# A change to a kernel

A Trainium2 kernel in raw Bass. Each change is traced through the code before it is run; then its result is given, and at the end why.

## The inputs

From the reference program:

~~~python
kernel_name = 'mk_prb_d1_jaxref_r4_0970cb'
_drawn_inputs = setup_inputs
def setup_inputs(seed: int=0):
    np.random.seed(seed)
    _w = jnp.asarray
    def _L0_attn_setup():
        import jax, jax.numpy as jnp
        import numpy as np
        B, L, D = (2, 512, 256)
        H, HD = (16, 64)
        LD = 64
        key = jax.random.key(seed)
        ks = jax.random.split(key, 6)
        s = lambda fan_in: 1.0 / np.sqrt(fan_in)
        x_bld = jax.random.normal(ks[0], (B, L, D), dtype=jnp.float32)
        Wq = jax.random.normal(ks[1], (D, H, HD), dtype=jnp.float32) * s(D)
        Wkv_down = jax.random.normal(ks[2], (D, LD), dtype=jnp.float32) * s(D)
        Wk_up = jax.random.normal(ks[3], (LD, H, HD), dtype=jnp.float32) * s(LD)
        Wv_up = jax.random.normal(ks[4], (LD, H, HD), dtype=jnp.float32) * s(LD)
        Wout = jax.random.normal(ks[5], (H, HD, D), dtype=jnp.float32) * s(H * HD)
        return {'x_bld': x_bld, 'Wq': Wq, 'Wkv_down': Wkv_down, 'Wk_up': Wk_up, 'Wv_up': Wv_up, 'Wout': Wout}
    _L0_attn_in = _L0_attn_setup()
    def _L0_ffn_setup():
        import jax, jax.numpy as jnp
        import numpy as np
        D_MODEL = 256
        key = jax.random.key(seed)
        k_x, k_w, k_a1, k_a2 = jax.random.split(key, 4)
        x = jax.random.normal(k_x, (4, 512, D_MODEL), dtype=jnp.float32)
        weight = jax.random.normal(k_w, (D_MODEL, D_MODEL), dtype=jnp.float32) * 0.02
        aux_weight1 = jax.random.normal(k_a1, (D_MODEL, D_MODEL), dtype=jnp.float32) * 0.02
        aux_weight2 = jax.random.normal(k_a2, (D_MODEL, D_MODEL), dtype=jnp.float32) * 0.02
        bias = jnp.zeros((D_MODEL,), dtype=jnp.float32)
        return {'x': x, 'weight': weight, 'aux_weight1': aux_weight1, 'aux_weight2': aux_weight2, 'bias': bias}
    _L0_ffn_in = _L0_ffn_setup()
    _d = {'L0_attn_x_bld': _L0_attn_in['x_bld'], 'L0_attn_Wq': _L0_attn_in['Wq'], 'L0_attn_Wkv_down': _L0_attn_in['Wkv_down'], 'L0_attn_Wk_up': _L0_attn_in['Wk_up'], 'L0_attn_Wv_up': _L0_attn_in['Wv_up'], 'L0_attn_Wout': _L0_attn_in['Wout'], 'L0_ffn_weight': _L0_ffn_in['weight'], 'L0_ffn_aux_weight1': _L0_ffn_in['aux_weight1'], 'L0_ffn_aux_weight2': _L0_ffn_in['aux_weight2'], 'L0_ffn_bias': _L0_ffn_in['bias']}
    _x0 = _d['L0_attn_x_bld']
    _d['L0_attn_x_bld'] = jax.random.normal(jax.random.fold_in(jax.random.key(seed), 1), (8, 1024, 256), dtype=_x0.dtype)
    del _x0
    return _d
def setup_inputs(seed=0):
    import zlib
    import numpy as np
    out = dict(_drawn_inputs(seed))
    spreads = {'L0_ffn_bias': (0.0, 0.1)}
    factors = {}
    for name, (base, spread) in spreads.items():
        noise = np.random.default_rng([zlib.crc32(name.encode()), seed]).standard_normal(out[name].shape)
        drawn = base * np.exp(spread * noise) if base else spread * noise
        out[name] = jnp.asarray(drawn.astype(out[name].dtype))
    for name, factor in factors.items():
        out[name] = (out[name] * factor).astype(out[name].dtype)
    return out
~~~

## The kernel

This version passes the check below. Parts that the changes do not touch are left out, as marked.

~~~python
from contextlib import ExitStack
import concourse.bass as bass
from concourse import mybir
ALU = mybir.AluOpType
ACT = mybir.ActivationFunctionType
AX = mybir.AxisListType
F32 = mybir.dt.float32
F32R = mybir.dt.float32r
P = 128
BANK = 512
LATENT = 64
HEADS, HD = 16, 64
OCTET = 8
OCTETS = HEADS // OCTET
PAIRS = OCTET // 2
MAX_BANKS = 3
LOWEST = -3.0e38
# ... lines 18 to 20 left out
BLOCKS = 8
SEGMENTS = 2 * OCTETS
UNITS = 4 * SEGMENTS
STEPS = OCTETS * BLOCKS * (BLOCKS + 1) // 2
SEG_STEPS = STEPS // SEGMENTS
AHEAD = 2
LAG = 2
ST_BANKS, PT_SLOTS, Y_SLOTS, SUM_SLOTS = 2, 4, 3, 3
# ... lines 29 to 31 left out
    return 0 if block in SEGMENT_BLOCKS[0] else 1
# ... lines 33 to 39 left out
def max_chunks(unit):
    keys = (block_of(unit) + 1) * P
    cuts = [(0, min(keys, BANK))] + ([(BANK, keys - BANK)] if keys > BANK else [])
    return [(unit, h, k0, w) for h in range(OCTET) for k0, w in cuts]
# ... lines 44 to 46 left out
def body_plan(batches):
# ... lines 48 to 51 left out
    for b in range(batches):
# ... lines 53 to 62 left out
        at = b * STEPS + 2 * SEG_STEPS
# ... lines 64 to 74 left out
    for u in range(batches * UNITS):
        last = first_step(u) + block_of(u)
# ... lines 77 to 83 left out
    for t, slot in enumerate(slots):
# ... lines 85 to 95 left out
        others = [item for item in due[t] if item[0] not in ("MT", "R", "F", "O")]
        st = [[("ST", (t, *step_of[t], g))] if t < n_steps else [] for g in range(2)]
        pv = [("PV", (t - LAG, *step_of[t - LAG]))] if LAG <= t < n_steps + LAG else []
        work = first[t] + st[0] + p1[0] + st[1] + others + p1[1] + pv + sum(p1[2:], [])
        n_chunks = len(chunks)
        on_pe = [k for k, item in enumerate(work) if item[0] not in OFF_PE]
        for k, item in enumerate(work):
            slot.append(item)
            if k in on_pe:
                done = on_pe.index(k) + 1
                while len(chunks) > (len(on_pe) - done) * n_chunks / len(on_pe):
                    slot.append(chunks.pop(0))
# ... lines 108 to 124 stand in the diff
    def __init__(self, plan):
        self.at = {}
        n = {}
        for kind, key in plan:
            group = "P0" if kind in P0_ITEMS else "P1" if kind in P1_ITEMS else kind
            for name in {group, kind}:
                self.at[name, kind, key] = n.get(name, 0)
                n[name] = n.get(name, 0) + 1
    def has(self, kind, key):
        return (kind, kind, key) in self.at
    def of(self, kind, key):
        return self.at[kind, kind, key]
    def p0(self, kind, key):
        return self.at["P0", kind, key]
    def p1(self, kind, key):
        return self.at["P1", kind, key]
def build(nc, x, Wq, Wkv_down, Wk_up, Wv_up, Wout, weight, aux1, aux2, bias, out):
    B, L, D = x.shape
    C = D // P
    IN_BODY = 2
# ... lines 145 to 147 left out
    with ctx:
        def sb(name, shape, dt=F32):
            return ctx.enter_context(nc.sbuf_tensor(name, shape, dt))
        names = []
        def sem(name):
            names.append(ctx.enter_context(nc.semaphore(name)))
            return names[-1]
# ... lines 155 to 157 left out
        k_ones = [sb(f"k_ones{i}", [LATENT + 1, L], F32R) for i in range(2)]
# ... lines 159 to 161 left out
        x_in = sb("x_in", [P, BLOCKS, D])
        xn = sb("xn", [P, BLOCKS, D])
        acc = sb("acc", [P, BLOCKS, D])
        xT_hi = sb("xT_hi", [P, C, L], F32R)
        xT_lo = sb("xT_lo", [P, C, L], F32R)
        y = sb("y", [P, Y_SLOTS, BANK])
        norm = sb("norm", [P, Y_SLOTS, BANK])
        wqk_hi = sb("wqk_hi", [P, C, HEADS * LATENT], F32R)
        wqk_lo = sb("wqk_lo", [P, C, HEADS * LATENT], F32R)
        wvo = sb("wvo", [P, HEADS // 2, D])
        wff_hi = sb("wff_hi", [P, C, D], F32R)
        wff_lo = sb("wff_lo", [P, C, D], F32R)
        wkv_hi = sb("wkv_hi", [P, C, 2 * LATENT], F32R)
        wkv_lo = sb("wkv_lo", [P, C, 2 * LATENT], F32R)
        bias_all = sb("bias_all", [P, D])
        ident = sb("ident", [P, P])
        ident_f = sb("ident_f", [P, LATENT])
        ident2 = sb("ident2", [P, LATENT], F32R)
        ones = sb("ones", [P, LATENT])
        causal = sb("causal", [P, L])
        maxima = sb("maxima", [P, 4, OCTET])
        maxima0 = sb("maxima0", [P, 4, OCTET])
        neg_rows = sb("neg_rows", [OCTET, 4, P], F32R)
        ff = sb("ff", [P, 4, D])
        stats = sb("stats", [P, BLOCKS, 6])
        mean_var = sb("mean_var", [P, BLOCKS, 2])
        ln = sb("ln", [P, 5, BLOCKS])
# ... lines 189 to 199 stand in the diff
        sqrt_done = sem("sqrt_done")
        xn_ready = sem("xn_ready")
        p0_full = sem("p0_full")
        p0_hi = sem("p0_hi")
        p0_free = sem("p0_free")
        q_twice = [sem(f"q_twice{j}") for j in range(PAIRS)]
        max_full = sem("max_full")
        max_free = sem("max_free")
        max_joined = sem("max_joined")
        row_ready = sem("row_ready")
        row_placed = [sem(f"row_placed{i}") for i in range(4)]
        st_full = sem("st_full")
        exp_done = sem("exp_done")
        pool_done = sem("pool_done")
        pv_done = sem("pv_done")
        y_copied = sem("y_copied")
        p1_full = sem("p1_full")
        p1_free = sem("p1_free")
        recip_done = sem("recip_done")
        y_normal = sem("y_normal")
        tanh_done = sem("tanh_done")
        ff_added = sem("ff_added")
        stored = [sem(f"stored{s}") for s in range(2)]
        wq_in = probs[:, 0:2, :].rearrange("p a n -> p (a n)").rearrange("p (c n) -> p c n", c=C)
        wqT = probs[:, 2:4, :].rearrange("p a n -> p (a n)").rearrange("p (j d) -> p j d", d=D)
        wk_in, wv_in = p_sum[0:LATENT, 0, :], p_sum[0:LATENT, 1, :]
        acc_flat = acc[:, :, :].rearrange("p a n -> p (a n)")
        wkT = acc_flat[:, 0:512].rearrange("p (j n) -> p j n", n=LATENT)
# ... lines 228 to 394 stand in the diff
                for c in chunks:
                    for n, (a, b) in enumerate(((0, 0), (0, 1), (1, 0))):
                        last = nc.tensor.matmul(dst, weights(a, c), moving(b, c),
                                                start=(c == 0 and n == 0),
# ... lines 399 to 410 stand in the diff
                    seg, par = unit // 4 % 2, unit // UNITS % 2
                    blk = slice(kb * P, (kb + 1) * P)
                    if g == 0 and s == 0 and count.has("MT", unit):
                        n = count.of("MT", unit)
                        pe.wait_ge(row_placed[n % 4], 16 * (n // 4 + 1))
# ... lines 416 to 418 left out
                    bank = st_bank[n % ST_BANKS]
                    nc.tensor.matmul(bank, k_hilo[par][:, blk],
# ... lines 421 to 425 left out
                elif kind == "PV":
                    t, unit, s = key
                    par = unit // UNITS % 2
                    for g in range(2):
# ... lines 430 to 435 left out
                        last = nc.tensor.matmul(y_bank[g * LATENT:(g + 1) * LATENT, :],
# ... lines 437 to 461 left out
                elif kind == "R":
# ... lines 463 to 465 left out
                    for g in range(2):
                        part = slice(g * BANK, (g + 1) * BANK)
                        src = (probs[:, last_step % PT_SLOTS, part] if block_of(key) == 0
                               else p_sum[:, key % SUM_SLOTS, part])
                        last = nc.tensor.matmul(p1_bank[g * LATENT:(g + 1) * LATENT, :], ones[:, :],
                                                src, start=True, stop=True)
                    last.then_inc(p1_full, 1)
                    n_p1 += 1
                elif kind in ("O0", "O"):
# ... lines 475 to 477 left out
                    for j in (0, 1) if kind == "O0" else (2, 3):
                        last = nc.tensor.matmul(p1_bank[:, 0:D], norm[:, key % Y_SLOTS, j * P:(j + 1) * P],
# ... lines 480 to 484 left out
                elif kind == "F":
                    p1_ready()
                    tok = slice(key[1] * P, (key[1] + 1) * P)
                    three_passes(p1_bank[:, 0:D], lambda a, c: (xT_hi, xT_lo)[a][:, c, tok],
                                 lambda b, c: (wff_hi, wff_lo)[b][:, c, :]).then_inc(p1_full, 1)
                    n_p1 += 1
                elif kind == "T":
                    p0_ready()
                    b, c, half = key
                    pe.wait_ge(xn_ready, count.of("LN3", b) + 1)
                    for k in range(4):
                        last = nc.tensor.transpose(p0_bank[:, k * P:(k + 1) * P],
                                                   xn[:, 4 * half + k, c * P:(c + 1) * P],
                                                   ident[:, :])
                    last.then_inc(p0_full, 1)
                    n_p0 += 1
                elif kind in ("K0", "K"):
                    if kind == "K0":
                        p0_ready()
                    tok = slice(key[1] * HALF, (key[1] + 1) * HALF)
                    last = three_passes(p0_bank, lambda a, c: (wkv_hi, wkv_lo)[a][:, c, :],
                                        lambda b, c: (xT_hi, xT_lo)[b][:, c, tok],
                                        chunks=[0 if kind == "K0" else 1])
                    if kind == "K":
                        last.then_inc(p0_full, 1)
                        n_p0 += 1
                elif kind == "KN":
                    p0_ready()
                    for kb in range(BLOCKS):
                        last = nc.tensor.matmul(p0_bank[:, kb * LATENT:(kb + 1) * LATENT],
                                                k_hilo[key % 2][:, kb * P:(kb + 1) * P],
# ... lines 516 to 523 stand in the diff
                    last = three_passes(p0_bank, lambda a, c: (wqk_hi, wqk_lo)[a][:, c, at:at + P],
                                        lambda b, c: x_blocks((xT_hi, xT_lo)[b], c, seg),
                                        chunks=[0 if kind == "Q0" else 1])
                    if kind == "Q":
                        last.then_inc(p0_full, 1)
                        n_p0 += 1
                if kind == "MAX":
                    n_max_of[key[0]] = n_max
        n_max_of = {}
# ... lines 533 to 541 stand in the diff
            for kind, key in plan:
                if kind == "ST":
                    t, unit, s, g = key
                    old = t - PT_SLOTS
                    act.wait_ge(st_full, 2 * t + g + 1)
                    if g == 0 and old >= 0:
# ... lines 548 to 550 left out
                        if diagonal and block_of(old_unit) == 0:
                            act.wait_ge(p1_full, count.p1("R", old_unit) + 1)
# ... lines 553 to 559 left out
                elif kind == "PV" and key[2] == block_of(key[1]):
# ... lines 561 to 564 left out
                    nc.scalar.activation(y[:, unit % Y_SLOTS, :], y_bank, ACT.Copy).then_inc(y_copied, 1)
                elif kind == "MT":
                    act.wait_ge(p1_full, count.p1(kind, key) + 1)
# ... lines 568 to 570 left out
                    nc.scalar.activation(neg_rows[:, n % 4, :], p1_bank[0:OCTET, 0:P], ACT.Copy,
                                         scale=-1.0).then_inc(p1_free, 1)
                elif kind == "R":
                    act.wait_ge(p1_full, count.p1(kind, key) + 1)
                    if key >= Y_SLOTS:
                        act.wait_ge(p1_full, count.p1("O", key - Y_SLOTS) + 1)
                    nc.scalar.activation(norm[:, key % Y_SLOTS, :], p1_bank,
                                         ACT.Copy).then_inc(p1_free, 1)
                elif kind == "FT":
                    n = count.of("F", key)
# ... lines 581 to 591 stand in the diff
                                             ACT.Copy).then_inc(p0_hi, 2)
                    elif kind == "K":
                        par, tok = key[0] % 2, slice(key[1] * HALF, (key[1] + 1) * HALF)
                        nc.scalar.activation(k_hilo[par][:, tok], p0_bank,
                                             ACT.Copy).then_inc(p0_hi, 1)
                        nc.scalar.activation(k_ones[par][0:LATENT, tok], p0_bank[0:LATENT, :],
                                             ACT.Copy).then_inc(p0_hi, 1)
                    elif kind == "KN":
                        nc.scalar.activation(
                            latent[key % 2][:, :, :].rearrange("p b n -> p (b n)"), p0_bank,
                            ACT.Copy).then_inc(p0_hi, 2)
                    elif kind == "Q":
                        seg, j = key
                        segment_left(seg)
                        for g in range(2):
# ... lines 607 to 614 stand in the diff
                nonlocal n_chain
                n_chain += 1
                ins.then_inc(ln_chain, 1)
                dve.wait_ge(ln_chain, n_chain)
            for kind, key in plan:
                if kind == "MAX":
                    unit, h, k0, w = key
                    dve.wait_ge(max_full, n_max + 1)
                    bank = max_bank[n_max % MAX_BANKS][:, 0:w]
                    if h == 0 and k0 == 0 and count.has("MT", unit - 4):
                        dve.wait_ge(p1_full, count.p1("MT", unit - 4) + 1)
                    if k0 + w == (block_of(unit) + 1) * P:
                        nc.vector.tensor_tensor_reduce(
                            bank, bank, causal[:, L - w:L], 1.0, LOWEST, ALU.add,
                            ALU.max, maxima[:, unit % 4, h:h + 1]).then_inc(max_free, 1)
# ... lines 630 to 652 left out
                elif kind == "O":
# ... lines 654 to 657 left out
                    else:
                        dve.wait_ge(p1_free, count.p1("O", key - OCTET) + 1)
                    nc.vector.tensor_tensor(acc[:, i, :], acc[:, i, :], p1_bank[:, 0:D],
                                            ALU.add).then_inc(p1_free, 1)
                elif kind == "F":
                    n = count.of("F", key)
                    dve.wait_ge(p1_full, count.p1(kind, key) + 1)
                    if n >= 2:
                        dve.wait_ge(tanh_done, n - 1)
                    nc.vector.tensor_tensor(ff[:, n % 2, :], bias_all[:, :], p1_bank[:, 0:D],
                                            ALU.add).then_inc(p1_free, 1)
                elif kind == "FA":
                    b, i = key
                    n = count.of("FA", key)
                    dve.wait_ge(tanh_done, n + 1)
                    if b > 0:
# ... lines 674 to 682 stand in the diff
                    for i in range(BLOCKS):
                        last = nc.vector.bn_aggr(mean_var[:, i, :], stats[:, i, :])
                    chained(last)
                    nc.vector.tensor_scalar(ln[:, 0, :], mean_var[:, :, 1], EPS, None,
                                            ALU.add).then_inc(var_ready, 1)
                elif kind == "LN3":
                    dve.wait_ge(sqrt_done, count.of("LN2", key) + 1)
                    chained(nc.vector.reciprocal(ln[:, 2, :], ln[:, 1, :]))
                    chained(nc.vector.tensor_tensor(ln[:, 3, :], ln[:, 2, :], ln[:, 2, :],
                                                    ALU.mult))
                    chained(nc.vector.tensor_tensor(ln[:, 4, :], ln[:, 3, :], ln[:, 0, :],
                                                    ALU.mult))
                    chained(nc.vector.tensor_scalar(ln[:, 3, :], ln[:, 4, :], -0.5, 1.5, ALU.mult,
                                                    ALU.add))
                    chained(nc.vector.tensor_tensor(ln[:, 1, :], ln[:, 2, :], ln[:, 3, :],
                                                    ALU.mult))
                    for i in range(BLOCKS):
                        last = nc.vector.tensor_scalar(xn[:, i, :], x_in[:, i, :],
                                                       mean_var[:, i, 0:1], ln[:, 1, i:i + 1],
# ... lines 702 to 708 stand in the diff
                        nc.vector.tensor_tensor(xT_lo[:, c, tok], p0_bank,
                                                xT_hi[:, c, tok].bitcast(F32),
                                                ALU.subtract).then_inc(p0_free, 1)
                    elif kind == "KL":
                        par, tok = key[0] % 2, slice(key[1] * HALF, (key[1] + 1) * HALF)
                        nc.vector.tensor_tensor(k_hilo[par][LATENT:P, tok], p0_bank[LATENT:P, :],
                                                k_hilo[par][LATENT:P, tok].bitcast(F32),
                                                ALU.subtract).then_inc(p0_free, 1)
                    elif kind == "KN":
                        dve.sem_inc(p0_free, 1)
                    elif kind == "QL":
                        seg, j = key
                        for g in range(2):
                            rows = slice(g * LATENT, (g + 1) * LATENT)
                            last = nc.vector.tensor_tensor(
# ... lines 724 to 726 left out
        def gpsimd_program(pool, plan):
            count = Count(plan)
            for kind, key in plan:
# ... lines 730 to 735 left out
                if s == 0:
                    v = probs[:, slot, part].rearrange("p (h q) -> p h q", q=P)
                    nc.gpsimd.affine_select(
                        out=v, in_=v, pattern=[[0, 4], [1, P]], compare_op=ALU.is_ge, fill=0.0,
                        base=0, channel_multiplier=-1).then_inc(pool_done, 1)
# ... lines 741 to 753 left out
        def sync_program(sp, plan, turn):
            count = Count(plan)
            for kind, key in plan:
# ... lines 757 to 771 left out
                elif kind == "O" and octet_of(key) == 1:
                    i = block_of(key)
                    sp.wait_ge(p1_free, count.p1(kind, key) + 1)
                    sp.dma_start(out_by_turn[turn, key // UNITS, i * P:(i + 1) * P, :],
                                 acc[:, i, :]).then_inc(stored[segment_kind(i)], 16)
                elif kind == "X":
                    sp.wait_ge(ff_added, BLOCKS * key)
                    at = (turn + key // IN_BODY) % (B // IN_BODY) if key >= IN_BODY else turn
                    nxt = x_by_turn[at, key % IN_BODY]
                    sp.dma_start(x_in[:, :, :], nxt.rearrange("(i p) d -> p i d", p=P)
                                 ).then_inc(x_loaded, 16)
            for j in range(PAIRS):
                sp.wait_ge(q_twice[j], 32 * sum(k == "Q" and key[1] == j for k, key in plan))
            turned = sum(k == "MT" for k, _ in plan)
            for i in range(min(4, turned)):
                sp.wait_ge(row_placed[i], 16 * ((turned - i + 3) // 4))
            outputs = sum(k == "O" and octet_of(u) == 1 for k, u in plan)
# ... lines 789 to 816 stand in the diff
    import numpy as np
    import concourse.bacc as bacc
    from concourse.bass_utils import run_bass_kernel_spmd
    nc = bacc.Bacc("TRN2", target_bir_lowering=False, num_devices=1)
    arrays, args = {}, []
    for name in _INS:
        a = np.ascontiguousarray(inputs[name])
        arrays[f"in_{name}"] = a
        args.append(nc.dram_tensor(f"in_{name}", a.shape, F32, kind="ExternalInput").ap())
    shape = arrays["in_L0_attn_x_bld"].shape
# ... lines 827 to 830 left out
~~~

## The check

Each version is built for the chip and then run in the instruction-level simulator with its race detector on. The run must end, and the outputs must be finite and agree with the reference within bounds. A version can fail by a data race, a semaphore race, a deadlock, NaN or inf, wrong values, a read of memory that it has not written, or a refusal by the build. The simulator fills memory that was never written with NaN and refuses most reads of bytes that still belong to an earlier tile.

## Change 1, to the kernel above

~~~diff
--- before.py
+++ after.py
@@ -108,17 +108,18 @@
         slot += chunks
     return [item for slot in slots for item in slot]
 def first_plan():
-    plan = [("LN1", 0), ("LN2", 0), ("LN3", 0)]
+    plan = [("LN1", 0), ("LN2", 0), ("W", "constants"), ("LN3", 0), ("W", "turn wq"),
+            ("T", (0, 0, 0)), ("W", "fold wqk")]
     for k in range(4):
-        plan += [("T", (0, k // 2, k % 2)), ("TL", (0, k // 2, k % 2))]
+        plan += [("T", (0, k // 2, k % 2))] * (k > 0) + [("TL", (0, k // 2, k % 2))]
     for k in range(2):
         plan += two_parts("K", (0, k)) + [("KL", (0, k))]
     plan.append(("KN", 0))
     for j in range(PAIRS):
         plan += two_parts("Q", (0, j)) + [("QL", (0, j))]
-    for u in range(AHEAD):
-        plan += [("MAX", c) for c in max_chunks(u)] + [("MT", u)]
-    return plan
+    maxima = [[("MAX", c) for c in max_chunks(u)] for u in range(AHEAD)]
+    return (plan + [("W", "turn others")] + maxima[0] + [("W", "fold wvo"), ("MT", 0)] + maxima[1]
+            + [("W", "fold wff"), ("MT", 1)])
 P0_ITEMS = ("T", "K", "KN", "Q")
 P1_ITEMS = ("MT", "R", "O", "F")
 class Count:
@@ -189,11 +190,16 @@
         ps = ctx.enter_context(nc.psum_tensor("ps", [P, 8, BANK], F32))
         st_bank = [ps[:, i, :] for i in range(ST_BANKS)]
         max_bank = [ps[:, ST_BANKS + i, :] for i in range(MAX_BANKS)]
-        y_bank, p0_bank, p1_bank = ps[:, 5, :], ps[:, 6, :], ps[:, 7, :]
-        loaded = sem("loaded")
-        dve_did = sem("dve_did")
-        pe_did = sem("pe_did")
-        pool_did = sem("pool_did")
+        y_bank, p1_bank = ps[:, 5, :], ps[:, 7, :]
+        wq_banks = [ps[:, n, :] for n in (2, 3, 4, 7)]
+        wk_bank = ps[:, 5, :]
+        wkv_loaded = sem("wkv_loaded")
+        wqk_loaded = sem("wqk_loaded")
+        others_loaded = sem("others_loaded")
+        consts_made = sem("consts_made")
+        w_full = sem("w_full")
+        w_copied = sem("w_copied")
+        w_split = sem("w_split")
         x_loaded = sem("x_loaded")
         ln_chain = sem("ln_chain")
         var_ready = sem("var_ready")
@@ -228,167 +234,172 @@
         wvT = acc_flat[:, 512:1024].rearrange("p (j n) -> p j n", n=LATENT)
         aux12 = acc_flat[:, 1024:1536].rearrange("p (c n) -> p c n", c=C)
         wT = acc_flat[:, 1536:2048].rearrange("p (c n) -> p c n", c=C)
-        wout_in = xn
+        wout_in = xn[:, :, :]
         w_in = y[:, 0, :].rearrange("p (c n) -> p c n", c=C)
         aux1_in = y[:, 1, :].rearrange("p (c n) -> p c n", c=C)
         aux2_in = y[:, 2, :].rearrange("p (c n) -> p c n", c=C)
         aux1T = norm[:, 0, :].rearrange("p (c n) -> p c n", c=C)
         wkv_in = norm[:, 1, 0:C * LATENT].rearrange("p (c n) -> p c n", c=C)
-        with nc.Block() as block:
-            @block.sync
-            def _(sp):
-                for dst, src in (
-                    (wq_in, Wq.rearrange("(c p) h k -> p c (h k)", p=P)),
-                    (wk_in, Wk_up.rearrange("c h k -> c (h k)")),
-                    (wv_in, Wv_up.rearrange("c h k -> c (h k)")),
-                    (aux1_in, aux1.rearrange("(c p) n -> p c n", p=P)),
-                    (w_in, weight.rearrange("(c p) n -> p c n", p=P)),
-                    (aux2_in, aux2.rearrange("(c p) n -> p c n", p=P)),
-                    (wout_in[:, :, :], Wout.rearrange("(j a) k o -> (a k) j o", a=2)),
-                    (wkv_in, Wkv_down.rearrange("(c p) n -> p c n", p=P)),
-                    (bias_all[:, :], bias.rearrange("(a n) -> a n", a=1).broadcast_to([P, D])),
-                    (x_in[:, :, :], x[0].rearrange("(i p) d -> p i d", p=P)),
-                ):
-                    sp.dma_start(dst, src).then_inc(loaded, 16)
-                sp.wait_ge(loaded, 160)
-            @block.gpsimd
-            def _(pool):
-                nc.gpsimd.memset(ident[:, :], 0.0).then_inc(pool_did, 1)
-                nc.gpsimd.memset(ident_f[:, :], 0.0).then_inc(pool_did, 1)
-                nc.gpsimd.memset(causal[:, :], 0.0).then_inc(pool_did, 1)
-                pool.wait_ge(pool_did, 3)
-                nc.gpsimd.affine_select(
-                    out=ident[:, :], in_=ident[:, :], pattern=[[-1, P]], compare_op=ALU.not_equal,
-                    fill=1.0, base=0, channel_multiplier=1).then_inc(pool_did, 1)
-                nc.gpsimd.affine_select(
-                    out=ident_f[:, :], in_=ident_f[:, :], pattern=[[-1, LATENT]],
-                    compare_op=ALU.not_equal, fill=1.0, base=0, channel_multiplier=1,
-                ).then_inc(pool_did, 1)
-                pool.wait_ge(pool_did, 5)
-                nc.gpsimd.affine_select(
-                    out=ident_f[:, :], in_=ident_f[:, :], pattern=[[-1, LATENT]],
-                    compare_op=ALU.not_equal, fill=1.0, base=-LATENT, channel_multiplier=1,
-                ).then_inc(pool_did, 1)
-                nc.gpsimd.affine_select(
-                    out=causal[:, L - P:L], in_=causal[:, L - P:L], pattern=[[-1, P]],
-                    compare_op=ALU.is_ge, fill=LOWEST, base=0, channel_multiplier=1,
-                ).then_inc(pool_did, 1)
-            @block.tensor
-            def _(pe):
-                pe.wait_ge(loaded, 160)
-                pe.wait_ge(pool_did, 7)
-                for j in range(HEADS // 2):
-                    for c in range(C):
-                        at = (j % 2) * D + c * P
-                        nc.tensor.transpose(ps[:, j // 2, at:at + P], wq_in[:, c, j * P:(j + 1) * P],
-                                            ident[:, :]).then_inc(pe_did, 1)
-                for n, w in ((4, wk_in), (5, wv_in)):
-                    for j in range(HEADS // 2):
-                        nc.tensor.transpose(ps[:, n, j * LATENT:(j + 1) * LATENT],
-                                            w[:, j * P:(j + 1) * P],
-                                            ident[0:LATENT, 0:LATENT]).then_inc(pe_did, 1)
-                for n, w in ((6, aux1_in), (7, w_in)):
-                    for k in range(C):
-                        for c in range(C):
-                            at = k * D + c * P
-                            nc.tensor.transpose(ps[:, n, at:at + P], w[:, c, k * P:(k + 1) * P],
-                                                ident[:, :]).then_inc(pe_did, 1)
-                pe.wait_ge(dve_did, 8)
-                for c in range(C):
-                    for k in range(C):
-                        nc.tensor.matmul(ps[:, 0, c * D:(c + 1) * D], aux1T[:, k, c * P:(c + 1) * P],
-                                         aux2_in[:, k, :], start=(k == 0),
-                                         stop=(k == C - 1)).then_inc(pe_did, 1)
-                for c in range(C):
-                    for h in range(HEADS):
-                        r = (h % 2) * HD
-                        at = (h // 2) * LATENT
-                        nc.tensor.matmul(ps[:, 2 + 2 * c + h % 2, at:at + LATENT],
-                                         wqT[r:r + HD, h // 2, c * P:(c + 1) * P],
-                                         wkT[r:r + HD, h // 2, :], start=True,
-                                         stop=True).then_inc(pe_did, 1)
-                for h in range(OCTET):
-                    r = (h % 2) * HD
-                    at = (h // 2 % 2) * D
-                    nc.tensor.matmul(ps[r:r + LATENT, 6 + h // 4, at:at + D],
-                                     wvT[r:r + HD, h // 2, :], wout_in[r:r + HD, h // 2, :],
-                                     start=True, stop=True).then_inc(pe_did, 1)
-                pe.wait_ge(dve_did, 8 + 1 + 8 + 2)
-                for c in range(C):
-                    for k in range(C):
-                        nc.tensor.matmul(ps[:, 1, c * D:(c + 1) * D], wT[:, k, c * P:(c + 1) * P],
-                                         aux12[:, k, :], start=(k == 0),
-                                         stop=(k == C - 1)).then_inc(pe_did, 1)
-                for h in range(OCTET, HEADS):
-                    r = (h % 2) * HD
-                    at = (h // 2 % 2) * D
-                    nc.tensor.matmul(ps[r:r + LATENT, 4 + h // 4, at:at + D],
-                                     wvT[r:r + HD, h // 2, :], wout_in[r:r + HD, h // 2, :],
-                                     start=True, stop=True).then_inc(pe_did, 1)
-            @block.vector
-            def _(dve):
-                turned = HEADS // 2 * C + HEADS + 2 * C * C
-                pe_first = turned + C * C + C * HEADS + OCTET
-                dve.wait_ge(pe_did, turned)
-                wqT_flat = wqT.rearrange("p j d -> p (j d)")
-                for n in range(4):
-                    nc.vector.tensor_copy(wqT_flat[:, n * BANK:(n + 1) * BANK],
-                                          ps[:, n, :]).then_inc(dve_did, 1)
-                nc.vector.tensor_copy(acc_flat[:, 0:512], ps[:, 4, :]).then_inc(dve_did, 1)
-                nc.vector.tensor_copy(acc_flat[:, 512:1024], ps[:, 5, :]).then_inc(dve_did, 1)
-                nc.vector.tensor_copy(norm[:, 0, :], ps[:, 6, :]).then_inc(dve_did, 1)
-                nc.vector.tensor_copy(acc_flat[:, 1536:2048], ps[:, 7, :]).then_inc(dve_did, 1)
-                dve.wait_ge(pe_did, pe_first)
-                nc.vector.tensor_copy(acc_flat[:, 1024:1536], ps[:, 0, :]).then_inc(dve_did, 1)
-                done = 9
-                for c in range(C):
-                    for g in range(2):
-                        hi, lo = (w[:, c, :].rearrange("p (j g n) -> p j g n", g=2, n=LATENT)
-                                  [:, :, g, :] for w in (wqk_hi, wqk_lo))
-                        bank = ps[:, 2 + 2 * c + g, :].rearrange("p (j n) -> p j n", n=LATENT)
-                        nc.vector.tensor_scalar(hi, bank, HD ** -0.5, None,
-                                                ALU.mult).then_inc(dve_did, 1)
-                        done += 1
-                        dve.wait_ge(dve_did, done)
-                        nc.vector.scalar_tensor_tensor(
-                            out=lo, in0=bank, scalar=HD ** -0.5,
-                            in1=hi.bitcast(F32), op0=ALU.mult,
-                            op1=ALU.subtract).then_inc(dve_did, 1)
-                        done += 1
-                for n in range(2):
-                    nc.vector.tensor_copy(wvo[:, 2 * n:2 * n + 2, :].rearrange("p j d -> p (j d)"),
-                                          ps[:, 6 + n, :]).then_inc(dve_did, 1)
-                    done += 1
-                dve.wait_ge(pe_did, pe_first + C * C + OCTET)
-                for n in range(2):
-                    nc.vector.tensor_copy(
-                        wvo[:, 4 + 2 * n:6 + 2 * n, :].rearrange("p j d -> p (j d)"),
-                        ps[:, 6 + n, :]).then_inc(dve_did, 1)
-                    done += 1
-                wff_hi_flat = wff_hi[:, :, :].rearrange("p c n -> p (c n)")
-                nc.vector.tensor_copy(wff_hi_flat, ps[:, 1, :]).then_inc(dve_did, 1)
-                dve.wait_ge(dve_did, done + 1)
-                nc.vector.tensor_tensor(wff_lo[:, :, :].rearrange("p c n -> p (c n)"), ps[:, 1, :],
-                                        wff_hi_flat.bitcast(F32), ALU.subtract).then_inc(dve_did, 1)
-                for r in range(2):
-                    cols = slice(r * LATENT, (r + 1) * LATENT)
-                    nc.vector.tensor_copy(wkv_hi[:, :, cols], wkv_in).then_inc(dve_did, 1)
-                    dve.wait_ge(dve_did, done + 3 + 2 * r)
-                    nc.vector.tensor_tensor(wkv_lo[:, :, cols], wkv_in,
-                                            wkv_hi[:, :, cols].bitcast(F32),
-                                            ALU.subtract).then_inc(dve_did, 1)
-                nc.vector.tensor_copy(ident2[:, :], ident_f[:, :]).then_inc(dve_did, 1)
-                nc.vector.memset(ones[:, :], 1.0).then_inc(dve_did, 1)
-                for i in range(2):
-                    nc.vector.tensor_scalar(k_ones[i][LATENT:LATENT + 1, :], causal[64:65, :], 0.0,
-                                            1.0, ALU.mult, ALU.add).then_inc(dve_did, 1)
-        nc.all_engine_barrier(sems_to_clear=range(names[0].num, names[-1].num + 1))
         def x_blocks(xT, c, seg):
             v = xT[:, c, :].rearrange("p (a b q) -> p a b q", a=2, b=4)
             return v[:, :, 0:4:3, :] if seg % 2 == 0 else v[:, :, 1:3, :]
         def columns(unit):
             return slice(PLACE[block_of(unit)] * P, (PLACE[block_of(unit)] + 1) * P)
-        def tensor_program(pe, plan):
+        def load_all(sp):
+            for dst, src, signal in (
+                (x_in[:, :, :], x[0].rearrange("(i p) d -> p i d", p=P), x_loaded),
+                (wkv_in, Wkv_down.rearrange("(c p) n -> p c n", p=P), wkv_loaded),
+                (wq_in, Wq.rearrange("(c p) h k -> p c (h k)", p=P), wqk_loaded),
+                (wk_in, Wk_up.rearrange("c h k -> c (h k)"), wqk_loaded),
+                (wv_in, Wv_up.rearrange("c h k -> c (h k)"), others_loaded),
+                (aux1_in, aux1.rearrange("(c p) n -> p c n", p=P), others_loaded),
+                (w_in, weight.rearrange("(c p) n -> p c n", p=P), others_loaded),
+                (aux2_in, aux2.rearrange("(c p) n -> p c n", p=P), others_loaded),
+                (bias_all[:, :], bias.rearrange("(a n) -> a n", a=1).broadcast_to([P, D]),
+                 others_loaded),
+                (wout_in, Wout.rearrange("(j a) k o -> (a k) j o", a=2), others_loaded),
+            ):
+                if dst is wout_in:
+                    sp.wait_ge(p0_full, 4)
+                sp.dma_start(dst, src).then_inc(signal, 16)
+        def make_constants(pool):
+            nc.gpsimd.memset(ident[:, :], 0.0).then_inc(consts_made, 1)
+            nc.gpsimd.memset(ident_f[:, :], 0.0).then_inc(consts_made, 1)
+            nc.gpsimd.memset(causal[:, :], 0.0).then_inc(consts_made, 1)
+            pool.wait_ge(consts_made, 3)
+            nc.gpsimd.affine_select(
+                out=ident[:, :], in_=ident[:, :], pattern=[[-1, P]], compare_op=ALU.not_equal,
+                fill=1.0, base=0, channel_multiplier=1).then_inc(consts_made, 1)
+            nc.gpsimd.affine_select(
+                out=ident_f[:, :], in_=ident_f[:, :], pattern=[[-1, LATENT]],
+                compare_op=ALU.not_equal, fill=1.0, base=0, channel_multiplier=1,
+            ).then_inc(consts_made, 1)
+            pool.wait_ge(consts_made, 5)
+            nc.gpsimd.affine_select(
+                out=ident_f[:, :], in_=ident_f[:, :], pattern=[[-1, LATENT]],
+                compare_op=ALU.not_equal, fill=1.0, base=-LATENT, channel_multiplier=1,
+            ).then_inc(consts_made, 1)
+            nc.gpsimd.affine_select(
+                out=causal[:, L - P:L], in_=causal[:, L - P:L], pattern=[[-1, P]],
+                compare_op=ALU.is_ge, fill=LOWEST, base=0, channel_multiplier=1,
+            ).then_inc(consts_made, 1)
+        def fold_on_pe(pe, what, p0_uses):
+            def square(bank, left, right):
+                for c in range(C):
+                    for k in range(C):
+                        last = nc.tensor.matmul(ps[:, bank, c * D:(c + 1) * D],
+                                                left[:, k, c * P:(c + 1) * P], right[:, k, :],
+                                                start=(k == 0), stop=(k == C - 1))
+                last.then_inc(w_full, 1)
+            def wvo_bank(bank, n):
+                for h in range(4 * n, 4 * n + 4):
+                    r, at = (h % 2) * HD, (h // 2 % 2) * D
+                    last = nc.tensor.matmul(ps[r:r + LATENT, bank, at:at + D],
+                                            wvT[r:r + HD, h // 2, :], wout_in[r:r + HD, h // 2, :],
+                                            start=True, stop=True)
+                last.then_inc(w_full, 1)
+            def transposes(dst, pieces):
+                for n, piece in enumerate(pieces):
+                    rows = piece.shape[0]
+                    last = nc.tensor.transpose(dst[:, n * rows:(n + 1) * rows], piece,
+                                               ident[0:rows, 0:rows])
+                last.then_inc(w_full, 1)
+            if what == "constants":
+                pe.wait_ge(consts_made, 7)
+                pe.wait_ge(w_split, CONSTANTS)
+            elif what == "turn wq":
+                pe.wait_ge(wqk_loaded, 32)
+                for n in range(4):
+                    transposes(wq_banks[n], [wq_in[:, c, j * P:(j + 1) * P]
+                                             for j in (2 * n, 2 * n + 1) for c in range(C)])
+                transposes(wk_bank, [wk_in[:, j * P:(j + 1) * P] for j in range(HEADS // 2)])
+            elif what == "fold wqk":
+                pe.wait_ge(w_copied, 5)
+                for c in range(C):
+                    for g in range(2):
+                        r = g * HD
+                        for j in range(HEADS // 2):
+                            last = nc.tensor.matmul(
+                                wq_banks[2 * c + g][:, j * LATENT:(j + 1) * LATENT],
+                                wqT[r:r + HD, j, c * P:(c + 1) * P], wkT[r:r + HD, j, :],
+                                start=True, stop=True)
+                        last.then_inc(w_full, 1)
+            elif what == "turn others":
+                pe.wait_ge(p0_free, p0_uses)
+                pe.wait_ge(others_loaded, 96)
+                transposes(ps[:, 5, :], [wv_in[:, j * P:(j + 1) * P] for j in range(HEADS // 2)])
+                for bank, w in ((0, aux1_in), (1, w_in)):
+                    transposes(ps[:, bank, :], [w[:, c, k * P:(k + 1) * P]
+                                                for k in range(C) for c in range(C)])
+            elif what == "fold wvo":
+                pe.wait_ge(w_copied, 12)
+                square(6, aux1T, aux2_in)
+                for n, bank in enumerate((5, 0, 1)):
+                    wvo_bank(bank, n)
+            elif what == "fold wff":
+                pe.wait_ge(w_copied, 14)
+                square(6, wT, aux12)
+                wvo_bank(5, 3)
+        def fold_on_act(act, what):
+            def copied(n, dst, bank, **scale):
+                act.wait_ge(w_full, n)
+                nc.scalar.activation(dst, bank, ACT.Copy, **scale).then_inc(w_copied, 1)
+            def wvo_part(n):
+                return wvo[:, 2 * n:2 * n + 2, :].rearrange("p j d -> p (j d)")
+            if what == "turn wq":
+                wqT_flat = wqT.rearrange("p j d -> p (j d)")
+                for n in range(4):
+                    copied(n + 1, wqT_flat[:, n * BANK:(n + 1) * BANK], wq_banks[n])
+                copied(5, acc_flat[:, 0:512], wk_bank)
+            elif what == "fold wqk":
+                for n in range(4):
+                    copied(6 + n, *wqk_part(wqk_hi, n), scale=HD ** -0.5)
+            elif what == "turn others":
+                copied(10, acc_flat[:, 512:1024], ps[:, 5, :])
+                copied(11, norm[:, 0, :], ps[:, 0, :])
+                copied(12, acc_flat[:, 1536:2048], ps[:, 1, :])
+            elif what == "fold wvo":
+                copied(13, acc_flat[:, 1024:1536], ps[:, 6, :])
+                for n, bank in enumerate((5, 0, 1)):
+                    copied(14 + n, wvo_part(n), ps[:, bank, :])
+            elif what == "fold wff":
+                copied(17, wff_hi[:, :, :].rearrange("p c n -> p (c n)"), ps[:, 6, :])
+                copied(18, wvo_part(3), ps[:, 5, :])
+        def wqk_part(w, n):
+            return (w[:, n // 2, :].rearrange("p (j g n) -> p j g n", g=2, n=LATENT)
+                    [:, :, n % 2, :], wq_banks[n].rearrange("p (j n) -> p j n", n=LATENT))
+        CONSTANTS = 8
+        def fold_on_dve(dve, what):
+            if what == "constants":
+                dve.wait_ge(wkv_loaded, 16)
+                dve.wait_ge(consts_made, 7)
+                both = [slice(r * LATENT, (r + 1) * LATENT) for r in range(2)]
+                for cols in both:
+                    nc.vector.tensor_copy(wkv_hi[:, :, cols], wkv_in).then_inc(w_split, 1)
+                nc.vector.tensor_copy(ident2[:, :], ident_f[:, :]).then_inc(w_split, 1)
+                nc.vector.memset(ones[:, :], 1.0).then_inc(w_split, 1)
+                for i in range(2):
+                    nc.vector.tensor_scalar(k_ones[i][LATENT:LATENT + 1, :], causal[64:65, :], 0.0,
+                                            1.0, ALU.mult, ALU.add).then_inc(w_split, 1)
+                dve.wait_ge(w_split, 2)
+                for cols in both:
+                    nc.vector.tensor_tensor(wkv_lo[:, :, cols], wkv_in,
+                                            wkv_hi[:, :, cols].bitcast(F32),
+                                            ALU.subtract).then_inc(w_split, 1)
+            elif what == "fold wqk":
+                for n in range(4):
+                    lo, bank = wqk_part(wqk_lo, n)
+                    dve.wait_ge(w_copied, 6 + n)
+                    nc.vector.scalar_tensor_tensor(
+                        out=lo, in0=bank, scalar=HD ** -0.5,
+                        in1=wqk_part(wqk_hi, n)[0].bitcast(F32), op0=ALU.mult,
+                        op1=ALU.subtract).then_inc(w_split, 1)
+            elif what == "fold wff":
+                dve.wait_ge(w_copied, 17)
+                nc.vector.tensor_tensor(wff_lo[:, :, :].rearrange("p c n -> p (c n)"), ps[:, 6, :],
+                                        wff_hi[:, :, :].rearrange("p c n -> p (c n)").bitcast(F32),
+                                        ALU.subtract).then_inc(w_split, 1)
+        def tensor_program(pe, plan, p0_banks):
             count = Count(plan)
             n_max = n_p0 = n_p1 = 0
             def three_passes(dst, weights, moving, chunks=range(C)):
@@ -399,12 +410,13 @@
                                                 stop=(c == C - 1 and n == 2))
                 return last
             def p0_ready():
-                if n_p0:
-                    pe.wait_ge(p0_free, n_p0)
+                if n_p0 >= len(p0_banks):
+                    pe.wait_ge(p0_free, n_p0 - len(p0_banks) + 1)
             def p1_ready():
                 if n_p1:
                     pe.wait_ge(p1_free, n_p1)
             for kind, key in plan:
+                p0_bank = p0_banks[n_p0 % len(p0_banks)]
                 if kind == "ST":
                     t, unit, s, g = key
                     kb = key_block(unit, s)
@@ -516,8 +528,12 @@
                                                 ident2[:, :], start=True, stop=True)
                     last.then_inc(p0_full, 1)
                     n_p0 += 1
+                elif kind == "W":
+                    fold_on_pe(pe, key, n_p0)
                 elif kind in ("Q0", "Q"):
                     if kind == "Q0":
+                        if count.has("W", "fold wqk"):
+                            pe.wait_ge(w_split, CONSTANTS + 4)
                         p0_ready()
                     seg, j = key
                     at = (seg % SEGMENTS // 2 * PAIRS + j) * P
@@ -533,9 +549,8 @@
         def count_joined(plan, unit):
             units = [key for kind, key in plan if kind == "MT" and block_of(key) >= 4]
             return units.index(unit) + 1
-        def scalar_program(act, plan):
+        def scalar_program(act, plan, p0_banks):
             count = Count(plan)
-            n_p0 = 0
             def segment_left(seg):
                 if seg >= 2:
                     act.wait_ge(st_full, 2 * (seg - 1) * SEG_STEPS)
@@ -581,11 +596,14 @@
                     act.wait_ge(p1_free, count.p1("F", key) + 1)
                     nc.scalar.activation(ff[:, 2 + n % 2, :], ff[:, n % 2, :],
                                          ACT.Tanh).then_inc(tanh_done, 1)
+                elif kind == "W":
+                    fold_on_act(act, key)
                 elif kind == "LN2":
                     act.wait_ge(var_ready, count.of("LN1", key) + 1)
                     nc.scalar.activation(ln[:, 1, :], ln[:, 0, :], ACT.Sqrt).then_inc(sqrt_done, 1)
                 elif kind in P0_ITEMS:
                     act.wait_ge(p0_full, count.p0(kind, key) + 1)
+                    p0_bank = p0_banks[count.p0(kind, key) % len(p0_banks)]
                     if kind == "T":
                         b, c, half = key
                         nc.scalar.activation(xT_hi[:, c, half * HALF:(half + 1) * HALF], p0_bank,
@@ -607,8 +625,7 @@
                             rows = slice(g * LATENT, (g + 1) * LATENT)
                             nc.scalar.activation(q_hi[seg % 2][rows, 2 * j + g, :],
                                                  p0_bank[rows, :], ACT.Copy).then_inc(p0_hi, 1)
-                    n_p0 += 1
-        def vector_program(dve, plan):
+        def vector_program(dve, plan, p0_banks):
             count = Count(plan)
             n_max = n_chain = 0
             def chained(ins):
@@ -674,9 +691,10 @@
                         dve.wait_ge(stored[segment_kind(i)], 16 * b * BLOCKS // 2)
                     nc.vector.tensor_tensor(acc[:, i, :], x_in[:, i, :], ff[:, 2 + n % 2, :],
                                             ALU.add).then_inc(ff_added, 1)
+                elif kind == "W":
+                    fold_on_dve(dve, key)
                 elif kind == "LN1":
-                    if key > 0:
-                        dve.wait_ge(x_loaded, 16 * (count.of("LN1", key) + 1))
+                    dve.wait_ge(x_loaded, 16 * (count.of("LN1", key) + 1))
                     for i in range(BLOCKS):
                         last = nc.vector.bn_stats(stats[:, i, :], x_in[:, i, :])
                     chained(last)
@@ -702,7 +720,9 @@
                                                        ALU.subtract, ALU.mult)
                     last.then_inc(xn_ready, 1)
                 elif kind in ("TL", "KL", "KN", "QL"):
-                    dve.wait_ge(p0_hi, 2 * count.p0(kind if kind == "KN" else kind[0], key) + 2)
+                    n = count.p0(kind if kind == "KN" else kind[0], key)
+                    dve.wait_ge(p0_hi, 2 * n + 2)
+                    p0_bank = p0_banks[n % len(p0_banks)]
                     if kind == "TL":
                         b, c, half = key
                         tok = slice(half * HALF, (half + 1) * HALF)
@@ -789,28 +809,32 @@
             if outputs:
                 for s in range(2):
                     sp.wait_ge(stored[s], 16 * outputs // 2)
-        def run(plan, turn):
+        def run(plan, turn, p0_banks, load=None, make_constants=None):
             with nc.Block() as block:
                 @block.tensor
                 def _(pe):
-                    tensor_program(pe, plan)
+                    tensor_program(pe, plan, p0_banks)
                 @block.scalar
                 def _(act):
-                    scalar_program(act, plan)
+                    scalar_program(act, plan, p0_banks)
                 @block.vector
                 def _(dve):
-                    vector_program(dve, plan)
+                    vector_program(dve, plan, p0_banks)
                 @block.gpsimd
                 def _(pool):
+                    if make_constants:
+                        make_constants(pool)
                     gpsimd_program(pool, plan)
                 @block.sync
                 def _(sp):
+                    if load:
+                        load(sp)
                     sync_program(sp, plan, turn)
             nc.all_engine_barrier(sems_to_clear=range(names[0].num, names[-1].num + 1))
-        run(first_plan(), 0)
+        run(first_plan(), 0, [ps[:, 6, :], ps[:, 0, :], ps[:, 1, :]], load_all, make_constants)
         plan = body_plan(IN_BODY)
         with nc.Fori(0, B // IN_BODY) as turn:
-            run(plan, turn)
+            run(plan, turn, [ps[:, 6, :]])
 _INS = ["L0_attn_x_bld", "L0_attn_Wq", "L0_attn_Wkv_down", "L0_attn_Wk_up", "L0_attn_Wv_up",
         "L0_attn_Wout", "L0_ffn_weight", "L0_ffn_aux_weight1", "L0_ffn_aux_weight2", "L0_ffn_bias"]
 def kernel(**inputs):
~~~

### Trace

1. The hunks in order.
- `first_plan`: adds "W" items and moves T(0,0,0) ahead of "fold wqk".
- PSUM names: p0 no longer has a fixed bank. `wq_banks` are 2, 3, 4, 7 and `wk_bank` is 5. New semaphores are `wkv_loaded`, `wqk_loaded`, `others_loaded`, `consts_made`, `w_full`, `w_copied`, `w_split`.
- The setup block and its barrier go. `load_all`, `make_constants`, `fold_on_pe`, `fold_on_act` and `fold_on_dve` replace them.
- `p0_ready` changes to a ring of `len(p0_banks)` banks, and `p0_bank` is chosen per item on PE, ACT and DVE.
- Q0 gains a `w_split` wait. LN1 always waits for `x_loaded`.
- `run` takes banks: 6, 0, 1 for the first plan and 6 alone for the body.

2. Loads. `x_loaded` gets 16, `wkv_loaded` 16, `wqk_loaded` 2·16 = 32. `others_loaded` gets wv, aux1, w, aux2, bias, wout: 6·16 = 96. Each wait asks for the full total, so completion order among DMAs does not matter; the Trainium skill's DMA page says only the full count means landed data. `wout_in` is `xn`, guarded by `sp.wait_ge(p0_full, 4)`. The fourth p0 completion is T(0,1,1), the last transpose that reads `xn`, and PE matmuls finish in order. The test `dst is wout_in` compares the same object, because `wout_in` is bound once. That overlay is safe.

3. Constants. Pool posts 3, then 2, then 2, so `consts_made` reaches 7. DVE posts 2 (hi), 1, 1, 2, then waits for 2, then posts 2 (lo): 8 = `CONSTANTS`. PE waits for both. Could LN3 be blocked? DVE meets "constants" before LN3 and needs only Pool and one DMA. There is no cycle.

4. Turn and fold of wqk. PE fills 2, 3, 4, 7, 5 and posts `w_full` 1..5. ACT copies them with `w_copied` 1..5. PE then runs T(0,0,0) into bank 6, waits for `w_copied` 5, and overwrites 2, 3, 4, 7, posting 6..9. ACT handles T(0,0,0) before `copied(6 + n, ...)`, and PE has issued that T first. DVE waits for `w_copied` 6..9 before reading the same bank, so ACT and DVE do not meet there. It raises `w_split` to 12, which Q0 demands. MAX comes after Q in the plan, so banks 2 to 4 are free by then, and bank 7 as well before MT.

5. p0 ring, by hand, first plan. `pe.wait_ge(p0_free, n_p0 - 3 + 1)` applies when n_p0 >= 3.
- use 0, T(0,0,0): bank 6, no wait.
- use 1, T(0,0,1): bank 0, no wait.
- use 2, T(0,1,0): bank 1, no wait.
- use 3, T(0,1,1): bank 6, p0_free >= 1.
- use 4, K(0,0): bank 0, p0_free >= 2.
- use 5, K(0,1): bank 1, p0_free >= 3.
- use 6, KN: bank 6, p0_free >= 4.
- use 7, Q j=0: bank 0, p0_free >= 5.
- use 10, Q j=3: bank 0, p0_free >= 8.
ACT and DVE take the same index from `count.p0`, so the banks agree. As bank recycling the counts through KN are right: use n needs use n-3 released.

6. Did the old wait carry anything besides the bank? Formerly `pe.wait_ge(p0_free, n_p0)` meant every earlier TL or KL was complete, so it also ordered the SBUF results of those items before PE read them. Take K(0,0). K0 has `p0_ready()` and gets p0_free >= 2: TL for uses 0 and 1, which are xT chunk 0, halves 0 and 1. It reads chunk 0, half 0, which is covered. Then kind "K" runs with `chunks=[1]`; the code calls `p0_ready()` only under `if kind == "K0"`. It reads `xT_hi[:, 1, 0:512]` and `xT_lo[:, 1, 0:512]`. These are written by ACT's T copy and DVE's TL for use 2, whose release is p0_free = 3. PE has waited only for 2.

7. Does some other PE wait close this? Between T(0,1,0) and K there are only `xn_ready` (posted before any T), p0_free >= 1 and p0_free >= 2. `w_copied` 5 was awaited before use 1. PE does not wait for `p0_hi` in T, K0 or K, all printed. Nothing orders DVE's `nc.vector.tensor_tensor(xT_lo[:, c, tok], ...)` for c=1, half 0 before the matmul's read. The two run on separate engines, and the skill's overview calls unsynchronised concurrent access a hazard.

8. The next places confirm the pattern. K(0,1) waits for 3, yet its chunk 1, half 1 comes from use 3, release 4. KN waits for 4, yet `k_hilo[key % 2][:, kb * P:(kb + 1) * P]` for all eight blocks is written by the ACT K copies and by KL, uses 4 and 5, releases 5 and 6. KL subtracts in place in rows 64..127 of that buffer, so the read overlaps a read-modify-write. Q at p0_free >= 5 has all four TL, so its xT reads are covered.

9. Remaining folds. "turn others" waits for p0_free = 11, so banks 0 and 1 are free, and bank 5 was copied at `w_copied` 5. ACT posts 10, 11, 12. "fold wvo" waits for 12 and uses 6, 5, 0, 1; ACT posts 13..16. "fold wff" waits for 14, which covers `aux12` and banks 6 and 5; w_full 17 and 18 follow. DVE waits for 17 before reading bank 6. The closing barrier covers the rest.

10. Body. With one bank the rule becomes n_p0 >= 1, wait n_p0: the old rule exactly. LN1's count wait for later keys is unchanged.

11. Weighing. The missing orders in steps 6 and 8 hold on every schedule, as no semaphore path exists. If PE arrives early it could also read unwritten bytes, but K0's matmuls give ACT and DVE some time, and the race detector judges the missing order itself. The forecast is a data race on `xT_hi`/`xT_lo` chunk 1 at the first K, with `k_hilo` at KN behind it.

Verdict before the run: it fails with a data race (chance of passing: 4 in 100).

### Result

The version failed with a data race.

~~~text
RaceCondition: Single-core race (core 0)
READ(xT_hi) without proper synchronization with prior op WRITE(xT_hi) which is Activation instruction #13, but this READ is only synchronized with Activation instructions through #12.
Prior Instruction I-333 : ACT Activation out=[dt.float32r@xT_hi_set+1024:[[2048, 128], [1, 512]]] in=[dt.float32@ps_set+512:[[4096, 128], [1, 512]], 0, 1, 0] func=ActivationFunctionType.Copy  update:S[p0_hi]+=2
Current Instruction I-137 :  PE Matmult out=[dt.float32@ps_set:[[4096, 128], [1, 512]]] in=[dt.float32r@xT_hi_set+1024:[[2048, 128], [1, 512]], dt.float32r@wkv_hi_set+128:[[256, 128], [1, 128]]] start_tensor_calc=False stop_tensor_calc=False tile_size=(128, 128) tile_position=(0, 0) 
~~~

## Trying a fix

Steps 6 and 7 found this fault. PE I-137 reads `xT_hi` chunk 1 (offset 1024) into bank 0 (`ps_set`), while ACT I-333 writes it from bank 1 with `p0_hi` +=2; PE is synchronized only through #12. Step 8 names the same slip at K(0,1) and KN. K must wait for `n_p0 - 1` releases, KN for all `n_p0`.

~~~diff
--- before.py
+++ after.py
@@ -514,4 +514,6 @@
                     if kind == "K0":
                         p0_ready()
+                    elif n_p0:
+                        pe.wait_ge(p0_free, n_p0 - 1)
                     tok = slice(key[1] * HALF, (key[1] + 1) * HALF)
                     last = three_passes(p0_bank, lambda a, c: (wkv_hi, wkv_lo)[a][:, c, :],
@@ -522,5 +524,5 @@
                         n_p0 += 1
                 elif kind == "KN":
-                    p0_ready()
+                    pe.wait_ge(p0_free, n_p0)
                     for kb in range(BLOCKS):
                         last = nc.tensor.matmul(p0_bank[:, kb * LATENT:(kb + 1) * LATENT],
~~~

K(0,0) now waits for 3 releases before chunk 1 and K(0,1) for 4, which cover the TLs they read; KN waits for 6, covering both KLs. Each awaited release precedes that item in the DVE plan and depends on no later PE work, so no cycle arises. In the body the K wait is weaker than the one already made. The remaining risk is a second race in the folds or in the left-out MAX and MT lines; "turn others" waits for all 11 uses before them. Chance of passing: 85 in 100.

The patched version passed the check.

The pass bears out that the patch removes the reported race, which by the code is the work of the K wait alone, and no further fault shows in the simulator; the patched version was not run on a chip. The patch cures the fault and takes back only order that the data needs: K's first chunk still runs under the looser bank wait, while KN waits for every earlier use again because it reads what both KLs write. No run tested the KN hunk alone, so the need for it rests on the code. The printed lines show no other place to mend.

## Why change 1 failed

The deciding rule comes from the code and the message: the release of a PSUM bank by an older use does not prove that the data of a newer use is in SBUF. The earlier kernel waited at K0 for every previous use, so its bank wait also ordered the SBUF results.

A chip could read stale or half-updated data: the Trainium skill's overview page says that the engines run independently and calls unsynchronised access to the same memory a real hazard.

The trace in hindsight. The forecast of the trace was right. Step 6 decided it, and step 7 ruled out every other PE wait. Recounted, and holding: the ring waits 1, 2, 3, 4 and 8, `w_split` 12, `w_copied` 12 and 14, `p0_free` 11. The result settles the K(0,0) pair. The failing run stopped before it could report the K(0,1) and KN races of step 8; the patched version removes both, with waits for 4 and 6.

To carry over. When a wait is loosened, as here the release wait of a single PSUM bank that became a ring, list what the old wait also ordered in other memory, here SBUF, and check each later reader against the use that produced its data, including second halves of a split item that carry no wait.
